# DLRM tower: reordered one-hot lookup and table split, chunked splitting of the first-layer weights, and an unsplit fp32 first layer for the last batch

A Trainium2 kernel in raw Bass, reviewed for correctness before it was run.

## The reference

~~~python
import numpy as np
import jax
import jax.numpy as jnp
def _softmax(x, axis=-1):
    return jax.nn.softmax(x, axis=axis)
def _gelu(x):
    return jax.nn.gelu(x, approximate=True)
def _silu(x):
    return jax.nn.silu(x)
def _sigmoid(x):
    return jax.nn.sigmoid(x)
def _layernorm(x, axis=-1, eps=1e-05):
    m = jnp.mean(x, axis=axis, keepdims=True)
    v = jnp.var(x, axis=axis, keepdims=True)
    return (x - m) / jnp.sqrt(v + eps)
def _scatter_add(tgt, idx, src, axis=0):
    return tgt.at[idx].add(src)
def _segment_sum(src, seg, n):
    return jax.ops.segment_sum(src, seg, n)
kernel_name = 'mk_dlrm_tower_d1_rec_r8_f4e223'
def setup_inputs(seed: int=0):
    np.random.seed(seed)
    _w = jnp.asarray
    def _rec_inputs():
        import jax
        import jax.numpy as jnp
        _tk = jax.random.key(seed)
        ids = jnp.stack([jax.random.randint(jax.random.fold_in(_tk, 200 + f), (512,), 0, v, jnp.int32) for f, v in enumerate([1000, 1250, 1000, 125000, 1000, 12500, 1000, 1000, 1000, 1000, 1250, 1000, 1000, 1250, 1000, 12500, 12500, 1250, 12500, 1000, 1250, 1250, 1250, 1250, 1000, 12500])], axis=1)
        tbl_0 = 0.05 * jax.random.normal(jax.random.fold_in(_tk, 500 + 0), (1000, 128), jnp.float32)
        tbl_1 = 0.05 * jax.random.normal(jax.random.fold_in(_tk, 500 + 1), (1250, 128), jnp.float32)
        tbl_2 = 0.05 * jax.random.normal(jax.random.fold_in(_tk, 500 + 2), (1000, 128), jnp.float32)
        tbl_3 = 0.05 * jax.random.normal(jax.random.fold_in(_tk, 500 + 3), (125000, 128), jnp.float32)
        tbl_4 = 0.05 * jax.random.normal(jax.random.fold_in(_tk, 500 + 4), (1000, 128), jnp.float32)
        tbl_5 = 0.05 * jax.random.normal(jax.random.fold_in(_tk, 500 + 5), (12500, 128), jnp.float32)
        tbl_6 = 0.05 * jax.random.normal(jax.random.fold_in(_tk, 500 + 6), (1000, 128), jnp.float32)
        tbl_7 = 0.05 * jax.random.normal(jax.random.fold_in(_tk, 500 + 7), (1000, 128), jnp.float32)
        tbl_8 = 0.05 * jax.random.normal(jax.random.fold_in(_tk, 500 + 8), (1000, 128), jnp.float32)
        tbl_9 = 0.05 * jax.random.normal(jax.random.fold_in(_tk, 500 + 9), (1000, 128), jnp.float32)
        tbl_10 = 0.05 * jax.random.normal(jax.random.fold_in(_tk, 500 + 10), (1250, 128), jnp.float32)
        tbl_11 = 0.05 * jax.random.normal(jax.random.fold_in(_tk, 500 + 11), (1000, 128), jnp.float32)
        tbl_12 = 0.05 * jax.random.normal(jax.random.fold_in(_tk, 500 + 12), (1000, 128), jnp.float32)
        tbl_13 = 0.05 * jax.random.normal(jax.random.fold_in(_tk, 500 + 13), (1250, 128), jnp.float32)
        tbl_14 = 0.05 * jax.random.normal(jax.random.fold_in(_tk, 500 + 14), (1000, 128), jnp.float32)
        tbl_15 = 0.05 * jax.random.normal(jax.random.fold_in(_tk, 500 + 15), (12500, 128), jnp.float32)
        tbl_16 = 0.05 * jax.random.normal(jax.random.fold_in(_tk, 500 + 16), (12500, 128), jnp.float32)
        tbl_17 = 0.05 * jax.random.normal(jax.random.fold_in(_tk, 500 + 17), (1250, 128), jnp.float32)
        tbl_18 = 0.05 * jax.random.normal(jax.random.fold_in(_tk, 500 + 18), (12500, 128), jnp.float32)
        tbl_19 = 0.05 * jax.random.normal(jax.random.fold_in(_tk, 500 + 19), (1000, 128), jnp.float32)
        tbl_20 = 0.05 * jax.random.normal(jax.random.fold_in(_tk, 500 + 20), (1250, 128), jnp.float32)
        tbl_21 = 0.05 * jax.random.normal(jax.random.fold_in(_tk, 500 + 21), (1250, 128), jnp.float32)
        tbl_22 = 0.05 * jax.random.normal(jax.random.fold_in(_tk, 500 + 22), (1250, 128), jnp.float32)
        tbl_23 = 0.05 * jax.random.normal(jax.random.fold_in(_tk, 500 + 23), (1250, 128), jnp.float32)
        tbl_24 = 0.05 * jax.random.normal(jax.random.fold_in(_tk, 500 + 24), (1000, 128), jnp.float32)
        tbl_25 = 0.05 * jax.random.normal(jax.random.fold_in(_tk, 500 + 25), (12500, 128), jnp.float32)
        _rk = jax.random.fold_in(_tk, 7)
        r_dense_features = -0.000520686 + 1.00062 * jax.random.normal(jax.random.fold_in(_rk, 101), (512, 128), jnp.float32)
        W_top1 = 0.0405887 * jax.random.normal(jax.random.fold_in(_tk, 801), (607, 512), jnp.float32)
        W_top2 = 0.0441942 * jax.random.normal(jax.random.fold_in(_tk, 802), (512, 256), jnp.float32)
        W_top3 = 0.0625 * jax.random.normal(jax.random.fold_in(_tk, 803), (256, 1), jnp.float32)
        b_top1 = jnp.zeros((512,), jnp.float32)
        b_top2 = jnp.zeros((256,), jnp.float32)
        return (r_dense_features, ids, tbl_0, tbl_1, tbl_2, tbl_3, tbl_4, tbl_5, tbl_6, tbl_7, tbl_8, tbl_9, tbl_10, tbl_11, tbl_12, tbl_13, tbl_14, tbl_15, tbl_16, tbl_17, tbl_18, tbl_19, tbl_20, tbl_21, tbl_22, tbl_23, tbl_24, tbl_25, W_top1, b_top1, W_top2, b_top2, W_top3)
    r_dense_features, ids, tbl_0, tbl_1, tbl_2, tbl_3, tbl_4, tbl_5, tbl_6, tbl_7, tbl_8, tbl_9, tbl_10, tbl_11, tbl_12, tbl_13, tbl_14, tbl_15, tbl_16, tbl_17, tbl_18, tbl_19, tbl_20, tbl_21, tbl_22, tbl_23, tbl_24, tbl_25, W_top1, b_top1, W_top2, b_top2, W_top3 = _rec_inputs()
    def _L0_rec_setup():
        import jax, jax.numpy as jnp
        import numpy as np
        F = 26
        N = F + 1
        _TRIU_I, _TRIU_J = np.triu_indices(N, k=1)
        key = jax.random.key(seed)
        k1, k2 = jax.random.split(key)
        B, D = (2048, 128)
        dense_features = jax.random.normal(k1, (B, D), dtype=jnp.float32)
        sparse_features = jax.random.normal(k2, (B, F, D), dtype=jnp.float32)
        return {'dense_features': dense_features, 'sparse_features': sparse_features}
    _L0_rec_all = _L0_rec_setup()
    _L0_rec_in = {k: v for k, v in _L0_rec_all.items() if k in ()}
    del _L0_rec_all
    return {'r_dense_features': r_dense_features, 'ids': ids, 'tbl_0': tbl_0, 'tbl_1': tbl_1, 'tbl_2': tbl_2, 'tbl_3': tbl_3, 'tbl_4': tbl_4, 'tbl_5': tbl_5, 'tbl_6': tbl_6, 'tbl_7': tbl_7, 'tbl_8': tbl_8, 'tbl_9': tbl_9, 'tbl_10': tbl_10, 'tbl_11': tbl_11, 'tbl_12': tbl_12, 'tbl_13': tbl_13, 'tbl_14': tbl_14, 'tbl_15': tbl_15, 'tbl_16': tbl_16, 'tbl_17': tbl_17, 'tbl_18': tbl_18, 'tbl_19': tbl_19, 'tbl_20': tbl_20, 'tbl_21': tbl_21, 'tbl_22': tbl_22, 'tbl_23': tbl_23, 'tbl_24': tbl_24, 'tbl_25': tbl_25, 'W_top1': W_top1, 'b_top1': b_top1, 'W_top2': W_top2, 'b_top2': b_top2, 'W_top3': W_top3}
def reference(r_dense_features, ids, tbl_0, tbl_1, tbl_2, tbl_3, tbl_4, tbl_5, tbl_6, tbl_7, tbl_8, tbl_9, tbl_10, tbl_11, tbl_12, tbl_13, tbl_14, tbl_15, tbl_16, tbl_17, tbl_18, tbl_19, tbl_20, tbl_21, tbl_22, tbl_23, tbl_24, tbl_25, W_top1, b_top1, W_top2, b_top2, W_top3):
    import jax
    import jax.numpy as jnp
    def _L0_rec_ref(dense_features, sparse_features):
        import jax, jax.numpy as jnp
        import numpy as np
        F = 26
        N = F + 1
        _TRIU_I, _TRIU_J = np.triu_indices(N, k=1)
        combined = jnp.concatenate([dense_features[:, None, :], sparse_features], axis=1)
        interactions = jnp.einsum('bnd,bmd->bnm', combined, combined)
        interactions_flat = interactions[:, _TRIU_I, _TRIU_J]
        return jnp.concatenate([dense_features, interactions_flat], axis=1)
    e = jnp.stack([tbl_0[ids[:, 0]], tbl_1[ids[:, 1]], tbl_2[ids[:, 2]], tbl_3[ids[:, 3]], tbl_4[ids[:, 4]], tbl_5[ids[:, 5]], tbl_6[ids[:, 6]], tbl_7[ids[:, 7]], tbl_8[ids[:, 8]], tbl_9[ids[:, 9]], tbl_10[ids[:, 10]], tbl_11[ids[:, 11]], tbl_12[ids[:, 12]], tbl_13[ids[:, 13]], tbl_14[ids[:, 14]], tbl_15[ids[:, 15]], tbl_16[ids[:, 16]], tbl_17[ids[:, 17]], tbl_18[ids[:, 18]], tbl_19[ids[:, 19]], tbl_20[ids[:, 20]], tbl_21[ids[:, 21]], tbl_22[ids[:, 22]], tbl_23[ids[:, 23]], tbl_24[ids[:, 24]], tbl_25[ids[:, 25]]], axis=1)
    z = _L0_rec_ref(r_dense_features, e)
    z = z.reshape(z.shape[0], -1)
    h = jnp.concatenate([z, r_dense_features], axis=1)
    h = jnp.maximum(h @ W_top1 + b_top1, 0.0)
    h = jnp.maximum(h @ W_top2 + b_top2, 0.0)
    y = h @ W_top3
    return y
_drawn_inputs = setup_inputs
def setup_inputs(seed=0):
    import zlib
    import numpy as np
    out = dict(_drawn_inputs(seed))
    spreads = {'b_top1': (0.0, 0.1), 'b_top2': (0.0, 0.1)}
    factors = {}
    for name, (base, spread) in spreads.items():
        noise = np.random.default_rng([zlib.crc32(name.encode()), seed]).standard_normal(out[name].shape)
        drawn = base * np.exp(spread * noise) if base else spread * noise
        out[name] = jnp.asarray(drawn.astype(out[name].dtype))
    for name, factor in factors.items():
        out[name] = (out[name] * factor).astype(out[name].dtype)
    return out
~~~

## The kernel before

This version passed the check below.

~~~python
from contextlib import ExitStack
import concourse.bass as bass
from concourse import mybir
F32 = mybir.dt.float32
F32R = mybir.dt.float32r
F16 = mybir.dt.float16
I32 = mybir.dt.int32
U32 = mybir.dt.uint32
ALU = mybir.AluOpType
ACT = mybir.ActivationFunctionType
P = 128
QUAD = 32
ONE_HOT = (0, 2, 4, 6, 7, 8, 9, 11)
def runs(fields):
    out, i = [], 0
    while i < len(fields):
        step = fields[i + 1] - fields[i] if i + 1 < len(fields) else 1
        n = 1
        while i + n < len(fields) and fields[i + n] - fields[i + n - 1] == step:
            n += 1
        out.append((i, fields[i], step, n))
        i += n
    return out
def dlrm_tower(nc, dense, ids, tables, w_top1, b_top1, w_top2, b_top2, w_top3, out):
    B, D = dense.shape
    F = ids.shape[1]
    N = F + 1
    T = B // P
    H1, H2 = w_top1.shape[1], w_top2.shape[1]
    O1, O2 = H1 // P, H2 // P
    M = N - 1
    CH = -(-M // (P // QUAD))
    NQ = P // QUAD
    assert D == P and B == T * P and N <= QUAD
    gathered = [f for f in range(F) if f not in ONE_HOT]
    groups = [gathered[i:i + 4] for i in range(0, len(gathered), 4)]
    NG = len(groups)
    S = len(ONE_HOT)
    TP = [max(p for p in range(1, P + 1) if tables[f].shape[0] % p == 0) for f in ONE_HOT]
    TC = [tables[f].shape[0] // p for f, p in zip(ONE_HOT, TP)]
    assert max(tables[f].shape[0] for f in ONE_HOT) <= 2048
    TPX, TCX = max(TP), max(TC)
    C1 = CH + 1
    BATCHES = ((0, T - 1), (T - 1, T))
    BW = max(b - a for a, b in BATCHES) * P
    HALF = P // 2
    SPAN = 8
    GANGS = P // (4 * SPAN)
    with ExitStack() as ctx:
        def sb(name, shape, dt):
            return ctx.enter_context(nc.sbuf_tensor(name, shape, dt))
        def ps(name, shape, dt):
            return ctx.enter_context(nc.psum_tensor(name, shape, dt))
        def sem(name):
            return ctx.enter_context(nc.semaphore(name))
        ids_i = sb("ids_i", [P, T, F], I32)
        ids_h = sb("ids_h", [P, T, F], F16)
        ident = sb("ident", [P, P], F32)
        ident_h = sb("ident_h", [P, P], F16)
        row_i = sb("row_i", [P, TCX], I32)
        row_of = {tc: sb(f"row_of{tc}", [P, tc], F32) for tc in sorted(set(TC))}
        row_of_i = {tc: sb(f"row_of_i{tc}", [P, tc], I32) for tc in sorted(set(TC))}
        dense_r = sb("dense_r", [P, T, D], F32)
        dense_t = sb("dense_t", [P, B], F32)
        dense_hi = sb("dense_hi", [P, B], F32R)
        dense_lo = sb("dense_lo", [P, B], F32R)
        rows = sb("rows", [P, 2, len(gathered), D], F32)
        table = sb("table", [TPX, 2, TCX, D], F32)
        table_hi = sb("table_hi", [TPX, 2, TCX, D], F32R)
        table_lo = sb("table_lo", [TPX, 2, TCX, D], F32R)
        ids_bc = sb("ids_bc", [P, 2, B], F32)
        one_hot = sb("one_hot", [P, 2, TCX, B], F32R)
        assert B == H1 and TCX == C1 and O2 == 2
        w1_hi, w1_lo = one_hot[:, 0], one_hot[:, 1]
        vecs_t = sb("vecs_t", [P, T, P, QUAD], F32)
        pairs = sb("pairs", [P, CH, P], F32)
        pairs_hi = sb("pairs_hi", [P, CH, BW], F32R)
        pairs_lo = sb("pairs_lo", [P, CH, BW], F32R)
        w1_pair = sb("w1_pair", [P, CH, H1], F32)
        w1_d = sb("w1_d", [P, 2, H1], F32)
        w2 = sb("w2", [P, O1, H2], F32)
        w3 = sb("w3", [P, O2], F32)
        b1 = sb("b1", [P, O1], F32)
        b2 = sb("b2", [P, O2], F32)
        h1 = sb("h1", [P, O1, BW], F32)
        h2 = ids_bc[:, :, 0:BW]
        y = sb("y", [1, P, T], F32)
        turned = [ps(f"turned{i}", [P, 4, P], F32) for i in range(2)]
        gram = [ps(f"gram{i}", [P, SPAN, P], F32) for i in range(2)]
        acc = [ps(f"acc{i}", [P, B], F32) for i in range(2)]
        ids_landed = sem("ids_landed")
        dense_landed = sem("dense_landed")
        table_landed = [sem(f"table_landed{s}") for s in range(S)]
        group_landed = [[sem(f"group_landed{t}_{j}") for j in range(NG)] for t in range(T)]
        w1_landed = sem("w1_landed")
        rest_landed = sem("rest_landed")
        ident_zero = sem("ident_zero")
        ident_ready = sem("ident_ready")
        iota_ready = sem("iota_ready")
        consts_ready = sem("consts_ready")
        pads_ready = sem("pads_ready")
        w1_zero = sem("w1_zero")
        w1_ready = sem("w1_ready")
        acc_ready = sem("acc_ready")
        acc_kept = sem("acc_kept")
        hi_ready = sem("hi_ready")
        lo_ready = sem("lo_ready")
        hot_ready = sem("hot_ready")
        turned_ready = sem("turned_ready")
        kept_act = sem("kept_act")
        kept_dve = sem("kept_dve")
        gram_ready = sem("gram_ready")
        moved_act = sem("moved_act")
        moved_dve = sem("moved_dve")
        pairs_hi_ready = sem("pairs_hi_ready")
        pairs_split = sem("pairs_split")
        w1_hi_ready = sem("w1_hi_ready")
        w1_lo_ready = sem("w1_lo_ready")
        dense_split = sem("dense_split")
        out_written = sem("out_written")
        uses = [("dense", None, None)] + [("hot", s, None) for s in range(S)]
        uses += [("group", t, j) for t in range(T) for j in range(NG)]
        number = {u: n for n, u in enumerate(uses)}
        by_act = [u[0] != "group" or n % 2 == 0 for n, u in enumerate(uses)]
        kept = {}
        for n, u in enumerate(uses):
            same = by_act[:n + 1].count(by_act[n])
            kept[n] = (kept_act if by_act[n] else kept_dve, same)
        acc_uses = [("ids", s, None) for s in range(S)]
        for a in range(len(BATCHES)):
            acc_uses += [("one", a, o) for o in range(O1)] + [("two", a, o) for o in range(O2)] + [("three", a, 0)]
        acc_number = {u: n for n, u in enumerate(acc_uses)}
        LAYERS_AMONG = [[] for _ in range(NG)]
        for i, u in enumerate([u for u in acc_uses if u[1] == 0 and u[0] != "ids"]):
            LAYERS_AMONG[min(1 + i // 2, NG - 1)].append(u)
        LAYERS_LAST = [u for u in acc_uses if u[1] == 1 and u[0] != "ids"]
        def vec_slots(t, n, step, count):
            v = vecs_t[:, t].rearrange("d b n -> d n b")
            return v[:, n:n + step * (count - 1) + 1:step, :]
        def gram_block(s, q, w, g):
            col = s * M + q * CH
            return gram[g % 2][QUAD * s:QUAD * s + QUAD, :, col:col + w].rearrange("n k c -> n c k")
        def pair_place(s, q, w, g):
            b = g % GANGS * SPAN * 4
            return pairs[QUAD * q:QUAD * q + QUAD, 0:w, b + s:b + 4 * SPAN:4]
        block = ctx.enter_context(nc.Block())
        @block.sync
        def _(sp):
            sp.dma_start(ids_i[:], ids.rearrange("(p t) f -> p t f", t=T)).then_inc(ids_landed, 16)
            sp.dma_start(dense_r[:], dense.rearrange("(p t) d -> p t d", t=T)).then_inc(dense_landed, 16)
            def load_table(s):
                src = tables[ONE_HOT[s]].rearrange("(p c) d -> p c d", c=TC[s])
                cut = TP[s] // 16 * 16
                if s >= 2:
                    sp.wait_ge(hi_ready, s - 1)
                    sp.wait_ge(lo_ready, s - 1)
                sp.dma_start(table[0:cut, s % 2, 0:TC[s], :], src[0:cut]).then_inc(table_landed[s], 16)
                sp.dma_start(table[cut:TP[s], s % 2, 0:TC[s], :], src[cut:TP[s]]).then_inc(table_landed[s], 16)
            def load_w1(m):
                q, c = divmod(m, CH)
                first = D + m * N - m * (m + 1) // 2
                sp.dma_start(w1_pair[QUAD * q + m + 1:QUAD * q + N, c, :],
                             w_top1[first:first + N - 1 - m, :]).then_inc(w1_landed, 16)
            for s in range(4):
                load_table(s)
            sp.wait_ge(w1_zero, 1)
            per = -(-M // (S - 4))
            for s in range(4, S):
                for m in range(per * (s - 4), min(M, per * (s - 3))):
                    load_w1(m)
                load_table(s)
            sp.dma_start(w1_d[:, 0, :], w_top1[0:D, :]).then_inc(w1_landed, 16)
            sp.dma_start(w1_d[:, 1, :], w_top1[w_top1.shape[0] - D:, :]).then_inc(w1_landed, 16)
            sp.dma_start(w2[:], w_top2.rearrange("(c p) n -> p c n", p=P)).then_inc(rest_landed, 16)
            with nc.allow_non_contiguous_dma(reason="biases and a column, one element per partition"):
                sp.dma_start(b1[:], b_top1.rearrange("(c p) -> p c", p=P)).then_inc(rest_landed, 16)
                sp.dma_start(b2[:], b_top2.rearrange("(c p) -> p c", p=P)).then_inc(rest_landed, 16)
                sp.dma_start(w3[:], w_top3.rearrange("(c p) o -> p (c o)", p=P)).then_inc(rest_landed, 16)
            sp.wait_ge(acc_kept, len(acc_uses))
            sp.dma_start(out.rearrange("(a b) o -> a (b o)", a=1),
                         y[:].rearrange("a p t -> a (p t)")).then_inc(out_written, 16)
            sp.wait_ge(out_written, 16)
        @block.gpsimd
        def _(pool):
            pool.memset(ident[:], 0.0).then_inc(ident_zero, 1)
            pool.wait_ge(ident_zero, 1)
            pool.affine_select(out=ident[:], in_=ident[:], compare_op=ALU.not_equal, fill=1.0, base=0,
                               pattern=[[-1, P]], channel_multiplier=1).then_inc(ident_ready, 1)
            for tc in sorted(row_of):
                pool.iota(row_of_i[tc][:], pattern=[[1, tc]], base=0, channel_multiplier=tc).then_inc(iota_ready, 1)
            pool.wait_ge(ids_landed, 16)
            at = {f: i for i, f in enumerate(gathered)}
            for t in range(T):
                for j, group in enumerate(groups):
                    if t >= 2:
                        pool.wait_ge(turned_ready, number["group", t - 2, j] + 1)
                    for f in group:
                        pool.indirect_dma_start(
                            rows[:, t % 2, at[f], :], None, tables[f],
                            bass.IndirectOffsetOnAxis(ap=ids_i[:, t, f:f + 1].bitcast(U32), axis=0),
                        ).then_inc(group_landed[t][j], 16)
        @block.vector
        def _(dve):
            dve.wait_ge(iota_ready, len(row_of))
            for tc in sorted(row_of):
                nc.vector.tensor_copy(row_of[tc][:], row_of_i[tc][:])
            dve.wait_ge(ident_ready, 1)
            nc.vector.tensor_copy(ident_h[:], ident[:])
            dve.wait_ge(ids_landed, 16)
            nc.vector.tensor_scalar(ids_h[:], ids_i[:], 2047.0, None, ALU.min).then_inc(consts_ready, 1)
            dve.wait_ge(consts_ready, 1)
            for s in range(S):
                dve.wait_ge(acc_kept, s + 1)
                if s >= 2:
                    dve.wait_ge(turned_ready, number["hot", s - 2, None] + 1)
                for c in range(TC[s]):
                    nc.vector.tensor_scalar(one_hot[0:TP[s], s % 2, c, :], ids_bc[0:TP[s], s % 2, :],
                                            row_of[TC[s]][0:TP[s], c:c + 1], None,
                                            ALU.is_equal).then_inc(hot_ready, 1)
                    if c == 0:
                        dve.wait_ge(hi_ready, s + 1)
                        nc.vector.tensor_tensor(table_lo[0:TP[s], s % 2, 0:TC[s], :],
                                                table[0:TP[s], s % 2, 0:TC[s], :],
                                                table_hi[0:TP[s], s % 2, 0:TC[s], :],
                                                ALU.subtract).then_inc(lo_ready, 1)
            def split_pairs(t, half):
                batch = [a for a, (x, z) in enumerate(BATCHES) if x <= t < z][0]
                src = pairs[:, :, half * HALF:half * HALF + HALF]
                at = (t - BATCHES[batch][0]) * P + half * HALF
                hi, lo = pairs_hi[:, :, at:at + HALF], pairs_lo[:, :, at:at + HALF]
                dve.wait_ge(moved_act, GANGS * t + 2 * half + 2)
                dve.wait_ge(moved_dve, GANGS * t + 2 * half + 2)
                if batch and half == 0:
                    dve.wait_ge(acc_ready, acc_number["one", batch - 1, O1 - 1] + 1)
                nc.vector.tensor_copy(hi, src).then_inc(pairs_hi_ready, 1)
                dve.wait_ge(pairs_hi_ready, 2 * t + half + 1)
                nc.vector.tensor_tensor(lo, src, hi, ALU.subtract).then_inc(pairs_split, 1)
            for t in range(T):
                for j in range(NG):
                    n = number["group", t, j]
                    if not by_act[n]:
                        dve.wait_ge(turned_ready, n + 1)
                        for at, f, step, count in runs(groups[j]):
                            last = nc.vector.tensor_copy(vec_slots(t, f + 1, step, count),
                                                         turned[n % 2][:, at:at + count, :])
                        last.then_inc(kept_dve, 1)
                for k in range(GANGS):
                    g = GANGS * t + k
                    dve.wait_ge(gram_ready, g + 1)
                    if k == 0 and t:
                        dve.wait_ge(pairs_split, 2 * t)
                    for s in (2, 3):
                        for q in range(NQ):
                            w = min(CH, M - CH * q)
                            last = nc.vector.tensor_copy(pair_place(s, q, w, g), gram_block(s, q, w, g))
                    last.then_inc(moved_dve, 1)
                    if k % 2:
                        split_pairs(t, k // 2)
                if t == 0:
                    dve.wait_ge(w1_landed, 16 * (M + 2))
                    nc.vector.tensor_tensor(w1_d[:, 0, :], w1_d[:, 0, :], w1_d[:, 1, :], ALU.add).then_inc(w1_ready, 1)
                if t == 1:
                    dve.wait_ge(kept_act, 1)
                    nc.vector.tensor_copy(dense_hi[:], dense_t[:]).then_inc(dense_split, 1)
                    dve.wait_ge(dense_split, 1)
                    nc.vector.tensor_tensor(dense_lo[:], dense_t[:], dense_hi[:], ALU.subtract).then_inc(dense_split, 1)
                    dve.wait_ge(w1_hi_ready, 1)
                    nc.vector.tensor_tensor(w1_lo[:, 0:CH, :], w1_pair[:], w1_hi[:, 0:CH, :], ALU.subtract)
                    nc.vector.tensor_tensor(w1_lo[:, CH, :], w1_d[:, 0, :], w1_hi[:, CH, :],
                                            ALU.subtract).then_inc(w1_lo_ready, 1)
        @block.scalar
        def _(act):
            def keep(n):
                kind, a, j = uses[n]
                act.wait_ge(turned_ready, n + 1)
                if kind == "dense":
                    for t in range(T):
                        nc.scalar.activation(vec_slots(t, 0, 1, 1), turned[n % 2][:, t:t + 1, :], ACT.Copy)
                    last = nc.scalar.activation(dense_t[:].rearrange("d (t b) -> d t b", t=T), turned[n % 2][:], ACT.Copy)
                elif kind == "hot":
                    v = vecs_t[:, :, :, ONE_HOT[a] + 1]
                    last = nc.scalar.activation(v, turned[n % 2][:], ACT.Copy)
                else:
                    for at, f, step, count in runs(groups[j]):
                        last = nc.scalar.activation(vec_slots(a, f + 1, step, count),
                                                    turned[n % 2][:, at:at + count, :], ACT.Copy)
                last.then_inc(kept_act, 1)
            def spread_kept(s):
                act.wait_ge(acc_ready, s + 1)
                if s >= 2:
                    act.wait_ge(hot_ready, sum(TC[:s - 1]))
                nc.scalar.activation(ids_bc[:, s % 2, :], acc[s % 2][:], ACT.Copy).then_inc(acc_kept, 1)
            def table_high(s):
                act.wait_ge(table_landed[s], 32)
                if s >= 2:
                    act.wait_ge(turned_ready, number["hot", s - 2, None] + 1)
                nc.scalar.activation(table_hi[0:TP[s], s % 2, 0:TC[s], :], table[0:TP[s], s % 2, 0:TC[s], :],
                                     ACT.Copy).then_inc(hi_ready, 1)
            spread_kept(0)
            table_high(0)
            keep(0)
            spread_kept(1)
            table_high(1)
            act.wait_ge(ident_ready, 1)
            for c in range(CH):
                last = nc.scalar.activation(w1_pair[:, c, :].rearrange("p (a b) -> p a b", b=P),
                                            ident[:].rearrange("p (a b) -> p a b", a=1).to_broadcast([P, H1 // P, P]),
                                            ACT.Copy, scale=0.0)
            last.then_inc(w1_zero, 1)
            for s in range(1, S):
                keep(number["hot", s - 1, None])
                if s + 1 < S:
                    spread_kept(s + 1)
                    table_high(s + 1)
                if s == 1:
                    for t in range(T):
                        nc.scalar.activation(vecs_t[:, t, :, N:QUAD], ident[:].rearrange("p (a b) -> p b a", a=1).to_broadcast([P, P, QUAD - N]),
                                             ACT.Copy, scale=0.0)
                    last = nc.scalar.activation(pairs[P - QUAD:P, M - CH * (NQ - 1):CH, :],
                                                ident[P - QUAD:P, :].rearrange("p (a b) -> p a b", a=1).to_broadcast([QUAD, NQ * CH - M, P]),
                                                ACT.Copy, scale=0.0)
                    last.then_inc(pads_ready, 1)
            keep(number["hot", S - 1, None])
            def layer_kept(kind, batch, o):
                n = acc_number[kind, batch, o]
                first, end = BATCHES[batch]
                w = (end - first) * P
                act.wait_ge(acc_ready, n + 1)
                if kind == "one":
                    last = nc.scalar.activation(h1[:, o, 0:w], acc[n % 2][:, 0:w], ACT.Relu, bias=b1[:, o:o + 1])
                elif kind == "two":
                    last = nc.scalar.activation(h2[:, o, 0:w], acc[n % 2][:, 0:w], ACT.Relu, bias=b2[:, o:o + 1])
                else:
                    last = nc.scalar.activation(y[0:1, :, first:end],
                                                acc[n % 2][0:1, 0:w].rearrange("a (t p) -> a p t", p=P), ACT.Copy)
                last.then_inc(acc_kept, 1)
            act.wait_ge(rest_landed, 64)
            for t in range(T):
                for j in range(NG):
                    if t == T - 1:
                        for u in LAYERS_AMONG[j]:
                            layer_kept(*u)
                    n = number["group", t, j]
                    if by_act[n]:
                        keep(n)
                for k in range(GANGS):
                    g = GANGS * t + k
                    act.wait_ge(gram_ready, g + 1)
                    if k == 0 and t:
                        act.wait_ge(pairs_split, 2 * t)
                    for s in (0, 1):
                        for q in range(NQ):
                            w = min(CH, M - CH * q)
                            last = nc.scalar.activation(pair_place(s, q, w, g), gram_block(s, q, w, g), ACT.Copy)
                    last.then_inc(moved_act, 1)
                if t == 0:
                    act.wait_ge(w1_ready, 1)
                    act.wait_ge(turned_ready, number["hot", S - 1, None] + 1)
                    nc.scalar.activation(w1_hi[:, 0:CH, :], w1_pair[:], ACT.Copy)
                    nc.scalar.activation(w1_hi[:, CH, :], w1_d[:, 0, :], ACT.Copy).then_inc(w1_hi_ready, 1)
            for u in LAYERS_LAST:
                layer_kept(*u)
        @block.tensor
        def _(pe):
            def bank_free(n):
                if n >= 2:
                    pe.wait_ge(*kept[n - 2])
            def spread_ids(s):
                if s >= 2:
                    pe.wait_ge(acc_kept, s - 1)
                for t in range(T):
                    col = ids_h[:, t, ONE_HOT[s]:ONE_HOT[s] + 1]
                    last = nc.tensor.matmul(acc[s % 2][:, t * P:t * P + P], col.to_broadcast([P, P]), ident_h[:],
                                            start=True, stop=True)
                last.then_inc(acc_ready, 1)
            pe.wait_ge(consts_ready, 1)
            spread_ids(0)
            pe.wait_ge(ident_ready, 1)
            pe.wait_ge(dense_landed, 16)
            for t in range(T):
                last = nc.tensor.transpose(turned[0][:, t, :], dense_r[:, t, :], ident[:])
            last.then_inc(turned_ready, 1)
            def layer(kind, batch, o):
                n = acc_number[kind, batch, o]
                first, end = BATCHES[batch]
                w = (end - first) * P
                oc = slice(o * P, o * P + P)
                pe.wait_ge(acc_kept, n - 1)
                if kind == "one":
                    if o == 0:
                        pe.wait_ge(pairs_split, 2 * end)
                        if batch == 0:
                            pe.wait_ge(w1_lo_ready, 1)
                            pe.wait_ge(dense_split, 2)
                    samples = slice(first * P, end * P)
                    for c in range(C1):
                        if c < CH:
                            x_hi, x_lo = pairs_hi[:, c, 0:w], pairs_lo[:, c, 0:w]
                        else:
                            x_hi, x_lo = dense_hi[:, samples], dense_lo[:, samples]
                        nc.tensor.matmul(acc[n % 2][:, 0:w], w1_hi[:, c, oc], x_hi, start=(c == 0), stop=False)
                        nc.tensor.matmul(acc[n % 2][:, 0:w], w1_hi[:, c, oc], x_lo, start=False, stop=False)
                        last = nc.tensor.matmul(acc[n % 2][:, 0:w], w1_lo[:, c, oc], x_hi,
                                                start=False, stop=(c == C1 - 1))
                elif kind == "two":
                    if o == 0:
                        pe.wait_ge(acc_kept, n)
                    for c in range(O1):
                        last = nc.tensor.matmul(acc[n % 2][:, 0:w], w2[:, c, oc], h1[:, c, 0:w],
                                                start=(c == 0), stop=(c == O1 - 1))
                else:
                    pe.wait_ge(acc_kept, n)
                    for c in range(O2):
                        last = nc.tensor.matmul(acc[n % 2][0:1, 0:w], w3[:, c:c + 1], h2[:, c, 0:w],
                                                start=(c == 0), stop=(c == O2 - 1))
                last.then_inc(acc_ready, 1)
            for s in range(S):
                if s + 1 < S:
                    spread_ids(s + 1)
                n = number["hot", s, None]
                bank_free(n)
                for c in range(TC[s]):
                    pe.wait_ge(hot_ready, sum(TC[:s]) + c + 1)
                    if c == 0:
                        pe.wait_ge(lo_ready, s + 1)
                    for part in (table_hi, table_lo):
                        last = nc.tensor.matmul(turned[n % 2][:], part[0:TP[s], s % 2, c, :],
                                                one_hot[0:TP[s], s % 2, c, :],
                                                start=(c == 0 and part is table_hi),
                                                stop=(c == TC[s] - 1 and part is table_lo))
                last.then_inc(turned_ready, 1)
            at = {f: i for i, f in enumerate(gathered)}
            for t in range(T):
                for j, group in enumerate(groups):
                    if t == T - 1:
                        if j == 0:
                            pe.wait_ge(rest_landed, 64)
                        for u in LAYERS_AMONG[j]:
                            layer(*u)
                    n = number["group", t, j]
                    bank_free(n)
                    pe.wait_ge(group_landed[t][j], 16 * len(group))
                    for i, f in enumerate(group):
                        last = nc.tensor.transpose(turned[n % 2][:, i, :], rows[:, t % 2, at[f], :], ident[:])
                    last.then_inc(turned_ready, 1)
                n = number["group", t, NG - 1]
                pe.wait_ge(*kept[n])
                pe.wait_ge(*kept[n - 1])
                if t == 0:
                    pe.wait_ge(kept_act, S + 1)
                    pe.wait_ge(pads_ready, 1)
                for k in range(GANGS):
                    g = GANGS * t + k
                    if g >= 2:
                        pe.wait_ge(moved_act, g - 1)
                        pe.wait_ge(moved_dve, g - 1)
                    for i in range(SPAN):
                        first = (k * SPAN + i) * 4
                        four = vecs_t[:, t, first:first + 4, :]
                        last = nc.tensor.matmul(gram[g % 2][:, i, 0:4 * M].rearrange("n (s m) -> n s m", m=M),
                                                four.rearrange("d s n -> d (s n)"), four[:, :, 0:M],
                                                start=True, stop=True)
                    last.then_inc(gram_ready, 1)
            for u in LAYERS_LAST:
                layer(*u)
def kernel(**inputs):
    import numpy as _np
    import concourse.bacc as _bacc
    from concourse import mybir as _mybir
    from concourse.bass_utils import run_bass_kernel_spmd as _run
    nc = _bacc.Bacc("TRN2", target_bir_lowering=False, num_devices=1)
    arrays, aps = {}, {}
    for name, value in inputs.items():
        a = _np.ascontiguousarray(value)
        arrays[f"in_{name}"] = a
        aps[name] = nc.dram_tensor(f"in_{name}", a.shape, _mybir.dt.from_np(a.dtype), kind="ExternalInput").ap()
    batch, fields = arrays["in_ids"].shape
    out = nc.dram_tensor("out_y", (batch, 1), _mybir.dt.float32, kind="ExternalOutput").ap()
    dlrm_tower(nc, aps["r_dense_features"], aps["ids"], [aps[f"tbl_{f}"] for f in range(fields)],
               aps["W_top1"], aps["b_top1"], aps["W_top2"], aps["b_top2"], aps["W_top3"], out)
    r = _run(nc, [arrays], core_ids=[0])
    return r.results[0]["out_y"]
~~~

## The change

The change shortens the critical path at both ends of the kernel. In the one-hot lookups the TensorEngine runs all high-part matmuls before the low-part ones, so the low half of the table can be produced later, and table 0 is loaded ahead of the dense rows. The first-layer weights are split into high and low float32r parts one chunk per gram step instead of in one block. The last batch of 128 samples skips the split of its pairs and multiplies fp32 operands directly, so its first layer can start once the pairs have been moved.

~~~diff
--- before.py
+++ after.py
@@ -61,10 +61,10 @@
         row_of = {tc: sb(f"row_of{tc}", [P, tc], F32) for tc in sorted(set(TC))}
         row_of_i = {tc: sb(f"row_of_i{tc}", [P, tc], I32) for tc in sorted(set(TC))}
         dense_r = sb("dense_r", [P, T, D], F32)
         dense_t = sb("dense_t", [P, B], F32)
-        dense_hi = sb("dense_hi", [P, B], F32R)
-        dense_lo = sb("dense_lo", [P, B], F32R)
+        dense_hi = sb("dense_hi", [P, BW], F32R)
+        dense_lo = sb("dense_lo", [P, BW], F32R)
         rows = sb("rows", [P, 2, len(gathered), D], F32)
         table = sb("table", [TPX, 2, TCX, D], F32)
         table_hi = sb("table_hi", [TPX, 2, TCX, D], F32R)
         table_lo = sb("table_lo", [TPX, 2, TCX, D], F32R)
@@ -142,13 +142,14 @@
             return gram[g % 2][QUAD * s:QUAD * s + QUAD, :, col:col + w].rearrange("n k c -> n c k")
         def pair_place(s, q, w, g):
             b = g % GANGS * SPAN * 4
             return pairs[QUAD * q:QUAD * q + QUAD, 0:w, b + s:b + 4 * SPAN:4]
+        def w1_chunk(c):
+            return w1_pair[:, c, :] if c < CH else w1_d[:, 0, :]
         block = ctx.enter_context(nc.Block())
         @block.sync
         def _(sp):
             sp.dma_start(ids_i[:], ids.rearrange("(p t) f -> p t f", t=T)).then_inc(ids_landed, 16)
-            sp.dma_start(dense_r[:], dense.rearrange("(p t) d -> p t d", t=T)).then_inc(dense_landed, 16)
             def load_table(s):
                 src = tables[ONE_HOT[s]].rearrange("(p c) d -> p c d", c=TC[s])
                 cut = TP[s] // 16 * 16
                 if s >= 2:
@@ -160,9 +161,11 @@
                 q, c = divmod(m, CH)
                 first = D + m * N - m * (m + 1) // 2
                 sp.dma_start(w1_pair[QUAD * q + m + 1:QUAD * q + N, c, :],
                              w_top1[first:first + N - 1 - m, :]).then_inc(w1_landed, 16)
-            for s in range(4):
+            load_table(0)
+            sp.dma_start(dense_r[:], dense.rearrange("(p t) d -> p t d", t=T)).then_inc(dense_landed, 16)
+            for s in range(1, 4):
                 load_table(s)
             sp.wait_ge(w1_zero, 1)
             per = -(-M // (S - 4))
             for s in range(4, S):
@@ -216,23 +219,24 @@
                 for c in range(TC[s]):
                     nc.vector.tensor_scalar(one_hot[0:TP[s], s % 2, c, :], ids_bc[0:TP[s], s % 2, :],
                                             row_of[TC[s]][0:TP[s], c:c + 1], None,
                                             ALU.is_equal).then_inc(hot_ready, 1)
-                    if c == 0:
+                    if c == 3:
                         dve.wait_ge(hi_ready, s + 1)
                         nc.vector.tensor_tensor(table_lo[0:TP[s], s % 2, 0:TC[s], :],
                                                 table[0:TP[s], s % 2, 0:TC[s], :],
                                                 table_hi[0:TP[s], s % 2, 0:TC[s], :],
                                                 ALU.subtract).then_inc(lo_ready, 1)
+            dve.wait_ge(kept_act, 1)
+            nc.vector.tensor_copy(dense_hi[:], dense_t[:, 0:BW]).then_inc(dense_split, 1)
+            dve.wait_ge(dense_split, 1)
+            nc.vector.tensor_tensor(dense_lo[:], dense_t[:, 0:BW], dense_hi[:], ALU.subtract).then_inc(dense_split, 1)
             def split_pairs(t, half):
-                batch = [a for a, (x, z) in enumerate(BATCHES) if x <= t < z][0]
                 src = pairs[:, :, half * HALF:half * HALF + HALF]
-                at = (t - BATCHES[batch][0]) * P + half * HALF
+                at = t * P + half * HALF
                 hi, lo = pairs_hi[:, :, at:at + HALF], pairs_lo[:, :, at:at + HALF]
                 dve.wait_ge(moved_act, GANGS * t + 2 * half + 2)
                 dve.wait_ge(moved_dve, GANGS * t + 2 * half + 2)
-                if batch and half == 0:
-                    dve.wait_ge(acc_ready, acc_number["one", batch - 1, O1 - 1] + 1)
                 nc.vector.tensor_copy(hi, src).then_inc(pairs_hi_ready, 1)
                 dve.wait_ge(pairs_hi_ready, 2 * t + half + 1)
                 nc.vector.tensor_tensor(lo, src, hi, ALU.subtract).then_inc(pairs_split, 1)
             for t in range(T):
@@ -253,22 +257,19 @@
                         for q in range(NQ):
                             w = min(CH, M - CH * q)
                             last = nc.vector.tensor_copy(pair_place(s, q, w, g), gram_block(s, q, w, g))
                     last.then_inc(moved_dve, 1)
-                    if k % 2:
+                    if k % 2 and t < T - 1:
                         split_pairs(t, k // 2)
-                if t == 0:
-                    dve.wait_ge(w1_landed, 16 * (M + 2))
-                    nc.vector.tensor_tensor(w1_d[:, 0, :], w1_d[:, 0, :], w1_d[:, 1, :], ALU.add).then_inc(w1_ready, 1)
-                if t == 1:
-                    dve.wait_ge(kept_act, 1)
-                    nc.vector.tensor_copy(dense_hi[:], dense_t[:]).then_inc(dense_split, 1)
-                    dve.wait_ge(dense_split, 1)
-                    nc.vector.tensor_tensor(dense_lo[:], dense_t[:], dense_hi[:], ALU.subtract).then_inc(dense_split, 1)
-                    dve.wait_ge(w1_hi_ready, 1)
-                    nc.vector.tensor_tensor(w1_lo[:, 0:CH, :], w1_pair[:], w1_hi[:, 0:CH, :], ALU.subtract)
-                    nc.vector.tensor_tensor(w1_lo[:, CH, :], w1_d[:, 0, :], w1_hi[:, CH, :],
-                                            ALU.subtract).then_inc(w1_lo_ready, 1)
+                    if g == 0:
+                        dve.wait_ge(w1_landed, 16 * (M + 2))
+                        nc.vector.tensor_tensor(w1_d[:, 0, :], w1_d[:, 0, :], w1_d[:, 1, :],
+                                                ALU.add).then_inc(w1_ready, 1)
+                    c = g - 3
+                    if 0 <= c < C1:
+                        dve.wait_ge(w1_hi_ready, c + 1)
+                        nc.vector.tensor_tensor(w1_lo[:, c, :], w1_chunk(c), w1_hi[:, c, :],
+                                                ALU.subtract).then_inc(w1_lo_ready, 1)
         @block.scalar
         def _(act):
             def keep(n):
                 kind, a, j = uses[n]
@@ -352,13 +353,15 @@
                         for q in range(NQ):
                             w = min(CH, M - CH * q)
                             last = nc.scalar.activation(pair_place(s, q, w, g), gram_block(s, q, w, g), ACT.Copy)
                     last.then_inc(moved_act, 1)
-                if t == 0:
-                    act.wait_ge(w1_ready, 1)
-                    act.wait_ge(turned_ready, number["hot", S - 1, None] + 1)
-                    nc.scalar.activation(w1_hi[:, 0:CH, :], w1_pair[:], ACT.Copy)
-                    nc.scalar.activation(w1_hi[:, CH, :], w1_d[:, 0, :], ACT.Copy).then_inc(w1_hi_ready, 1)
+                    if g == 0:
+                        act.wait_ge(turned_ready, number["hot", S - 1, None] + 1)
+                        act.wait_ge(w1_landed, 16 * (M + 2))
+                    if g < C1:
+                        if g == CH:
+                            act.wait_ge(w1_ready, 1)
+                        nc.scalar.activation(w1_hi[:, g, :], w1_chunk(g), ACT.Copy).then_inc(w1_hi_ready, 1)
             for u in LAYERS_LAST:
                 layer_kept(*u)
         @block.tensor
         def _(pe):
@@ -386,19 +389,25 @@
                 w = (end - first) * P
                 oc = slice(o * P, o * P + P)
                 pe.wait_ge(acc_kept, n - 1)
                 if kind == "one":
-                    if o == 0:
+                    if batch == 0 and o == 0:
                         pe.wait_ge(pairs_split, 2 * end)
-                        if batch == 0:
-                            pe.wait_ge(w1_lo_ready, 1)
-                            pe.wait_ge(dense_split, 2)
-                    samples = slice(first * P, end * P)
+                        pe.wait_ge(w1_lo_ready, C1)
+                        pe.wait_ge(dense_split, 2)
+                    if batch == 1 and o == 0:
+                        pe.wait_ge(moved_act, GANGS * T)
+                        pe.wait_ge(moved_dve, GANGS * T)
                     for c in range(C1):
+                        if batch == 1:
+                            x = pairs[:, c, :] if c < CH else dense_t[:, first * P:end * P]
+                            last = nc.tensor.matmul(acc[n % 2][:, 0:w], w1_chunk(c)[:, oc], x,
+                                                    start=(c == 0), stop=(c == C1 - 1))
+                            continue
                         if c < CH:
-                            x_hi, x_lo = pairs_hi[:, c, 0:w], pairs_lo[:, c, 0:w]
+                            x_hi, x_lo = pairs_hi[:, c, :], pairs_lo[:, c, :]
                         else:
-                            x_hi, x_lo = dense_hi[:, samples], dense_lo[:, samples]
+                            x_hi, x_lo = dense_hi[:], dense_lo[:]
                         nc.tensor.matmul(acc[n % 2][:, 0:w], w1_hi[:, c, oc], x_hi, start=(c == 0), stop=False)
                         nc.tensor.matmul(acc[n % 2][:, 0:w], w1_hi[:, c, oc], x_lo, start=False, stop=False)
                         last = nc.tensor.matmul(acc[n % 2][:, 0:w], w1_lo[:, c, oc], x_hi,
                                                 start=False, stop=(c == C1 - 1))
@@ -418,13 +427,14 @@
                 if s + 1 < S:
                     spread_ids(s + 1)
                 n = number["hot", s, None]
                 bank_free(n)
-                for c in range(TC[s]):
-                    pe.wait_ge(hot_ready, sum(TC[:s]) + c + 1)
-                    if c == 0:
-                        pe.wait_ge(lo_ready, s + 1)
-                    for part in (table_hi, table_lo):
+                for part in (table_hi, table_lo):
+                    for c in range(TC[s]):
+                        if part is table_hi:
+                            pe.wait_ge(hot_ready, sum(TC[:s]) + c + 1)
+                        if c == 0:
+                            pe.wait_ge(hi_ready if part is table_hi else lo_ready, s + 1)
                         last = nc.tensor.matmul(turned[n % 2][:], part[0:TP[s], s % 2, c, :],
                                                 one_hot[0:TP[s], s % 2, c, :],
                                                 start=(c == 0 and part is table_hi),
                                                 stop=(c == TC[s] - 1 and part is table_lo))
~~~

## The check

The check is the build for the chip, then a run in the instruction-level simulator with its race detector on. The run must end, and the outputs must be finite and agree with the reference within bounds. The ways it can end:

A. it passes
B. a data race: two accesses to the same memory (SBUF, PSUM or DRAM) that nothing orders, a PSUM bank conflict among them
C. a semaphore race: a wait that different increments can meet, or an increment or clear that is not ordered with a wait and can change what the wait sees
D. deadlock or hang: instructions wait on each other for ever, whether the build finds the cycle, the simulator stops, or the run times out
E. NaN or inf turns up in an output or on the way
F. wrong values: finite, but they differ from the reference by more than the check allows
G. a read of memory that was never written or still holds another tile's data, or an access out of bounds
H. the build refuses the kernel: no space, an operand or instruction that the hardware rules do not allow, or a check of the builder such as low-precision accumulation
I. the chip stops the program with an error

## The review, before the run

Sizes: T=4, S=8, every TC=8 and TP=125, CH=7, C1=8, M=26, NG=5, GANGS=4 (g runs 0..15), BW=384.

**`one_hot` reused as `w1_hi`/`w1_lo`.** This place deserves the least trust, because the split now starts during t=0 and is spread over many steps.
- ScalarE writes chunk g for g=0..7. At g==0 it first waits `turned_ready` ≥ 9, which the last matmul of hot 7 raises. Every read of both slots is then finished, and so are the VectorE writes that those reads waited for.
- VectorE writes `w1_lo[:, c, :]` at g=c+3 (3..10) after `w1_hi_ready` ≥ c+1. It therefore inherits the ScalarE wait.
- `w1_hi_ready` totals 8 and `w1_lo_ready` totals 8. The PE waits `pe.wait_ge(w1_lo_ready, C1)`, which is 8.

**`w1_pair` and `w1_d`.**
- 26+2 DMAs give 448. ScalarE and VectorE both wait for 16*28=448 at g==0, so no partial sum can satisfy the wait.
- The in-place add on `w1_d` raises `w1_ready`. ScalarE waits for it at g==CH and then raises `w1_hi_ready` to 8, and VectorE waits for that before it rereads `w1_d`. The same-engine read after write is closed.
- The PE's direct reads in batch 1 follow its earlier wait on `w1_lo_ready`, which comes after all of these.

**Table split at c==3.**
- c reaches 7, so the branch runs once per s.
- `table_lo` is overwritten only after `turned_ready` for s-2.
- The PE waits `hi_ready` ≥ s+1 before the high pass and `lo_ready` ≥ s+1 before the low pass. The low pass reuses `one_hot` chunks that the high pass already waited for.
- ScalarE overwrites `table_hi` for s+2 after hot s ends. That end lies behind `lo_ready`, so VectorE's read of `table_hi` is also finished.
- `start` falls on the first high matmul and `stop` on the last low one, in one bank with no other group open.

**`pairs`.**
- Splits now run for t=0..2 only, so `pairs_split` totals 6. The waits are 2*t ≤ 6 at the start of each t, and `2 * end` = 6 for batch 0.
- `pairs_hi` and `pairs_lo` are each written once per region, so dropping the old reuse wait is sound.
- At t=3 both movers wait for 6 before overwriting `pairs`. Batch 1 on the PE waits `moved_act` and `moved_dve` ≥ 16, which are exactly their totals, and nothing writes `pairs` afterwards.
- Partitions 96..127 of chunks 5 and 6 hold the zero pads. The PE waited `pads_ready`. Rows 27..31 of each quadrant come from zeroed `vecs_t` columns, so no unwritten bytes are read.

**`dense_hi`/`dense_lo`.** Shape [P,384] matches batch 0 (w=384). The split waits `kept_act` ≥ 1, which the `dense_t` copy raises, and then `dense_split` ≥ 1 before the subtract. Batch 1 reads `dense_t[:, 384:512]`, which is 128 columns and ordered by the PE's `kept_act` ≥ S+1.

**Deadlock.**
- VectorE at g=3 needs ScalarE's g=0 chunk. ScalarE at g=7 needs VectorE's g=0 add. Each engine raises its `moved_*` count before these waits, so the gram stream on the PE keeps going.
- VectorE at s, c==3 needs `table_high(s)`, which needs hot s-2 and table s. The load of table s needs only `lo_ready` s-1, already raised at s-2.
- PE layer one at t=3, j=1 needs `w1_lo_ready` 8 (VectorE g=10) and `pairs_split` 6 (VectorE g=11). Both belong to t=2.
- Moving the dense load behind table 0 only delays `dense_landed`. The first two tables have no reuse wait.

**Operand rules.** Batch 1 uses fp32 on both sides, as layer two already does. Its output is 128 columns of one bank. Batch 0 keeps float32r on both sides. SBUF use falls. PSUM remains 2+4+2 banks.

**Numerics.** The high and low products are the same set, summed in another order. Batch 1 uses unsplit fp32, including the summed dense weight in `w1_d[:, 0, :]`.

Chances: A 92%, B 2.5%, C 1%, D 1.5%, E 0.5%, F 1%, G 0.5%, H 1%, I 0%.
Forecast: A

## The result

The version passed the check.

## Which parts matter

Each of these was run through the same check:

- the change without its part at lines 226 to 234 (from `def split_pairs(t, half):`) of the kernel before: deadlocked ("DeadlockException: Deadlock detected! / simulate(): machine quiescent with 51 timeline(s) still parked — deadlock: /   core 0 I-116: parked on SemWait { wait: SyncWait { sync_type: semaphore, id: 140, ant_name: Some("acc_kept"), wait_mode: sem_ge_imm, wait_value: Some(22), wait_reg: None }, receive_overhead_ns: 0 }")
- the change without its part at lines 257 to 360 (from `if k % 2:`) of the kernel before: was refused by the build ("AssertionError: tensor_copy free size mismatch: AP[0] has 384 elements per partition, AP[1] has 512 elements per partition /   line 490, in kernel: dlrm_tower(nc, aps["r_dense_features"], aps["ids"], [aps[f"tbl_{f}"] for f in range(fields)], /   line 205, in dlrm_tower: @block.vector")
- the change without its part at lines 390 to 426 (from `if o == 0:`) of the kernel before: was refused by the build ("IndexError: slice (Some(384), Some(512), None) for dimension 1 is out of range [0, 384] for [128, 384] /   line 482, in kernel: dlrm_tower(nc, aps["r_dense_features"], aps["ids"], [aps[f"tbl_{f}"] for f in range(fields)], /   line 366, in dlrm_tower: @block.tensor")

## Why

The pass rests on every moved producer keeping a wait in front of its new consumers, and on the counts still meeting the waits. The sizes are T=4, S=8, CH=7, C1=8, M=26, GANGS=4, BW=384.

**First-layer weight chunks.** Before, ScalarE copied all high parts after `w1_ready`, which VectorE raises only after its own `w1_landed` wait. Now chunks 0 to 6 are copied before ScalarE waits for `w1_ready`. The new `act.wait_ge(w1_landed, 16 * (M + 2))` orders them after the weight loads. The loads are 26+2 DMAs, which add up to exactly 448, so no partial set of loads can meet it.

Chunk 7 reads `w1_d[:, 0, :]`, which VectorE sums in place, so `if g == CH` with `act.wait_ge(w1_ready, 1)` protects it. VectorE writes low chunk c at g=c+3 after `w1_hi_ready` reaches c+1. The PE waits `w1_lo_ready` for C1=8, and exactly 8 increments exist.

**The storage behind `w1_hi` and `w1_lo`.** It is `one_hot`. ScalarE has already passed `keep(number["hot", S - 1, None])`, which waits `turned_ready` for 9, before its loop over t. The same wait repeated at g==0 is therefore redundant.

**The last batch.** Splits now stop at t=2, so `pairs_split` ends at 6. Batch 0 waits for `2 * end` = 6, and the movers at t=3 wait for `2*t` = 6. Had batch 1 kept the old wait, it would have asked for 8 and hung (not run). It waits instead for `moved_act` and `moved_dve` at `GANGS * T` = 16, both exact totals, and nothing writes `pairs` afterwards.

**The smaller dense split.** The shape, the split and the matmul must change together, and the runs show it.
- Without the part from line 257, the build stops on 384 against 512 elements: the old t==1 copy still reads all of `dense_t`.
- Without the part from line 390, it stops on slice 384 to 512 of a 384-wide tile: the old batch 1 still reads `dense_hi`.
- The part from line 226 holds the moved dense split. Without it nothing raises `dense_split`, because the old t==1 block is gone too. On the PE, `pe.wait_ge(dense_split, 2)` stands in layer one of batch 0, at t=3, j=1. ScalarE's matching `layer_kept` then waits for `acc_ready`, so `acc_kept` stays at the 8 id spreads. The sync engine's final wait, `len(acc_uses)` = 8+14 = 22, stays parked, which is the wait the tool prints. The PE wait as root is read from the code, since one of 51 parked timelines is printed.

**The one-hot lookup.** The low split at `c == 3` means the first four `hot_ready` increments (c = 0 to 3) come before VectorE waits for `hi_ready`. `lo_ready` used to stand in front of the high and the low matmuls alike. The PE therefore needs its own `hi_ready` wait before the high pass. Leaving it out would let the PE read `table_hi` unordered with ScalarE's copy (not run). Every one-hot table has 1000 rows, so TC=8 and c reaches 3 each time.

**What is not settled.** All three removals break on shapes or on a missing producer. None isolates a single ordering wait, so those rest on the pass and on the code. No timing is shown, so nothing says whether the change is faster.

## On a chip

The pass covers one simulated run; how the chip rounds the float32r products of the first three sample tiles against the plain fp32 products of the last one is not shown. The timing of the finer interleaving between ScalarE, VectorE and the PE on hardware is not shown either.

## The review in hindsight

The forecast of A was right. The deciding step was counting each semaphore over every trip: `pairs_split` at 6 against waits of at most 6, `moved_act` and `moved_dve` at 16, `w1_lo_ready` at 8, `w1_landed` at 448. It also checked that each engine raises its `moved_*` count before it waits for the other's weight chunk, which closes the new cross-waits.

One detail was right but not the earliest guard, and one was loose; neither changed the result. It credited "At g==0 it first waits `turned_ready` ≥ 9" as the guard of the `one_hot` storage, although ScalarE had already met that value in `keep(number["hot", S - 1, None])`. It also said the load of table s "needs only `lo_ready` s-1", while the code waits for `hi_ready` as well.

It listed the `w1_landed` wait on ScalarE without saying that the old `w1_ready` wait had covered the loads, and that it now comes only before chunk 7.

## What to carry to other kernels

When a bulk step is cut into chunks or moved earlier, list what its old wait covered indirectly, and check that each chunk still has a wait for that. When a stage is dropped for some trips, recount its semaphore's total against every remaining wait. When a buffer shrinks or a producer moves, follow all its writers, readers and increments together: here leaving out one piece gave a size mismatch, a slice out of range or a deadlock. For loads that share a semaphore, wait for the full sum, since the Trainium skill's DMA page says an intermediate value does not tell which bytes have landed.
